# A change to a kernel

A Trainium2 kernel in raw Bass. Each change is traced through the code before it is run; then its result is given, and at the end why.

## The inputs

From the reference program:

~~~python
kernel_name = 'mk_gnn_preln_d4_gnn_r32_9aa2c1'
~~~

The reference program's inputs, by name, type and shape:

~~~text
x: float32 [3125, 256]
src: int32 [50000]
dst: int32 [50000]
edge_attr_5: float32 [50000, 5]
edge_weight: float32 [50000]
L0_gnn_edge_rep: float32 [6250, 256]
L0_gnn_W1: float32 [512, 256]
L0_gnn_g1: float32 [256]
L0_gnn_b1: float32 [256]
L0_gnn_W2a: float32 [256, 512]
L0_gnn_g2a: float32 [512]
L0_gnn_b2a: float32 [512]
L0_gnn_W2b: float32 [512, 256]
L0_gnn_g2b: float32 [256]
L0_gnn_b2b: float32 [256]
L0_gnn_epsilon: float32 []
L1_gnn_lin0_w: float32 [256, 256]
L1_gnn_lin0_b: float32 [256]
L1_gnn_conv_w: float32 [3, 256, 256]
L2_gnn_weight: float32 [256, 256]
L2_gnn_attn_l: float32 [4, 64]
L2_gnn_attn_r: float32 [4, 64]
L3_gnn_W1: float32 [256, 256]
L3_gnn_b1: float32 [256]
L3_gnn_W2: float32 [256, 256]
L3_gnn_b2: float32 [256]
L3_gnn_wa1: float32 [256]
L3_gnn_ba1: float32 [1]
L3_gnn_wa2: float32 [256]
L3_gnn_ba2: float32 [1]
~~~

## The kernel

This version passes the check below. Parts that the changes do not touch are left out, as marked.

~~~python
from contextlib import ExitStack
import concourse.bass as bass
from concourse import mybir
ALU = mybir.AluOpType
ACT = mybir.ActivationFunctionType
F32 = mybir.dt.float32
F32R = mybir.dt.float32r
BF16 = mybir.dt.bfloat16
F16 = mybir.dt.float16
U8 = mybir.dt.uint8
I32 = mybir.dt.int32
AX_X = mybir.AxisListType.X
# ... lines 13 to 15 left out
H = 256
NT = -(-N // P)
NP = NT * P
# ... lines 19 to 29 left out
NBAT = NCH // 8
KS = 416
NPASS = KS // 8
KQ = KS // 2
PAT = 17152
assert GRP * NG == NCH and NBAT * 8 == NCH and NPASS * 8 == KS and (NCH * P + NT * (P - 1)) // P <= KS
BN_EPS = 1e-5
SPARE = NP * LD
TINY = 1e-20
HEADS = 4
OC = H // HEADS
XW = H + 2 * HEADS
XE = H + HEADS
GROUPS = ((0, 4), (4, 3))
GROUPS_0 = ((0, 3), (3, 3), (6, 1))
UW = 2 * BLK
RING = 6
ROWS = 4
ALPHA = 0.9
VECS = (("g2a", 4), ("b2a", 4), ("g2b", 2), ("b2b", 2), ("lin0_b", 2), ("ab1", 2), ("wa1", 2))
V0 = {name: sum(n for _, n in VECS[:k]) for k, (name, _) in enumerate(VECS)}
LOADS = 6 + len(VECS) + 2
NPAIR = -(-NT // 2)
OUTT = 8
assert (NT - 1) % OUTT == 0
LG = 5
AHEAD = 1
DRAIN_AT = 3
NSPLIT = NT // LG
EARLY = 4
FRONT = ("ix", "base", "erT", "Q", "hT", "P", "mean")
FRONT_BANKS = (0, 4, 5, 6, 7)
SORT_G = EARLY + -(-NBAT // 3)
LEFT = (GRP - SORT_G) * NG
# ... lines 64 to 70 stand in the diff
TURN_LEAD = 2
TURN = 4
W3 = ((0, P), (P, P), (2 * P, P), (3 * P, BLK - 3 * P))
class Signal:
    def __init__(self, sem):
        self.sem, self.n, self.extra = sem, 0, 0
    def on(self, ins, by=1):
        ins.then_inc(self.sem, by)
        self.n += by
        return self.n + self.extra
def wait(eng, sem, value):
    if isinstance(value, int) and value <= 0:
        return
    eng.wait_ge(sem, value)
PASSES = ("agg0", "agg10", "agg11", "agg12", "agg3")
def groups_of(pi):
    return GROUPS_0 if pi == 0 else GROUPS
def units_of(pi):
    out = []
    for gi, (b0, nb) in enumerate(groups_of(pi)):
        if pi == 0:
            out += [(gi, t, (b,)) for t0 in range(0, NT, 2) for b in range(b0, b0 + nb) for t in range(t0, min(NT, t0 + 2))]
        else:
            out += [(gi, t, tuple(range(c, min(b0 + nb, c + 2)))) for t in range(NT) for c in range(b0, b0 + nb, 2)]
    return out
UNITS = [(pi, *u) for pi in range(5) for u in units_of(pi)]
FIRST = [min(q for q, u in enumerate(UNITS) if u[0] == pi) for pi in range(5)] + [len(UNITS)]
def unit_keys(q):
    pi, gi, _, blocks = UNITS[q]
    return [(groups_of(pi)[gi][0], j, b) for j in range(JH) for b in blocks]
def group_keys(pi, gi):
    return [k for q in range(FIRST[pi], FIRST[pi + 1]) if UNITS[q][1] == gi and UNITS[q][2] == NT - 1 for k in unit_keys(q)]
def group_start(pi, gi):
    return min(q for q in range(FIRST[pi], FIRST[pi + 1]) if UNITS[q][1] == gi)
# ... lines 105 to 146 left out
def gnn_kernel(nc, x, src, dst, edge_weight, edge_rep, W1, g1, b1, W2a, g2a, b2a, W2b, g2b, b2b,
# ... lines 148 to 168 left out
    with ExitStack() as ctx:
        def sb(name, shape, dt=F32):
            return ctx.enter_context(nc.sbuf_tensor(name, shape, dt))
        def sem(name):
            return ctx.enter_context(nc.semaphore(name))
# ... lines 174 to 176 left out
        tab_p = nc.dram_tensor("tab_p", (NP, H), F32).ap()
# ... lines 178 to 184 left out
        reg_at = -(-nc.sbuf_base // 32) * 32
        reg = sb("reg", [P, 6 * W_])
        def rounded(name, at, n):
            return nc.alloc_sbuf_tensor_at(name, [P, n], F32R, offset=reg_at + 4 * at)
        def typed(name, at, n, dt):
            return nc.alloc_sbuf_tensor_at(name, [P, n], dt, offset=at)
        def view(at, *dims):
            n = 1
            for d in dims:
                n *= d
            v = reg[:, at:at + n]
            if len(dims) == 1:
                return v
            if len(dims) == 2:
                return v.rearrange("p (a b) -> p a b", a=dims[0])
            return v.rearrange("p (a b c) -> p a b c", a=dims[0], b=dims[1])
        RA, RB, RC, RD, RE, RF = (k * W_ for k in range(6))
        x_nat = view(RA, NT, H)
        g_nat = view(RB, NT, H)
        gT = view(RC, JH, NP)
# ... lines 205 to 207 left out
        ring = [ring_t[:, k * UW:(k + 1) * UW] for k in range(RING)]
        zeros = ring_t[:, 0:BLK]
        R_AT = BLK
        L_AT = R_AT + NG * P
        LW = NG * (NG + 1) // 2 * P
        PAY2 = L_AT + LW
        assert PAY2 + 16 * NT <= RING * UW and NCH <= 16 * NT <= BLK
        cells_b = (ring_t[:, R_AT:R_AT + NG * P], view(6 * W_ - NG * P, NG * P))
        same = [typed(f"same{k}", ring_at + 4 * L_AT + 2 * k * LW, LW, BF16) for k in range(2)]
        S_AT = L_AT + LW // 2
        pos = ring_t[:, S_AT:S_AT + NCH]
        scan = [ring_t[:, S_AT + (1 + k) * NCH:S_AT + (2 + k) * NCH] for k in range(2)]
        masks = typed("masks", ring_at + 4 * (S_AT + 3 * NCH), 2 * NCH, U8)
        assert 4 * 3 * NCH + 2 * NCH <= 2 * LW
        pay2 = ring_t[:, PAY2:PAY2 + NCH]
        hw = [ring_t[:, o:o + 16 * NT].rearrange("p (k f) -> p k f", k=8) for o in (0, PAY2)]
        raw_src = view(RC, 4, P).bitcast(I32)
        raw_dst = view(RC + 4 * P, 4, P).bitcast(I32)
        raw_w = view(RC + 8 * P, 4, P)
        f_src, f_dst, cell_cp = view(RC + 12 * P, 4, P), view(RC + 16 * P, 4, P), view(RC + 20 * P, 4, P)
        q_nat, er_nat, erT = view(RD, NT, H), view(RE, NT, H), view(RF, JH, NP)
        q_low = rounded("q_low", RD, W_)
        en, en_odd = view(RD, NT, H), view(RB, NT, H)
        F0 = RE
        unit_at = F0
        unit_hot = [typed(f"unit_hot{k}", reg_at + 4 * unit_at + 2 * k * 8 * P, 8 * P, BF16) for k in range(2)]
        at = F0 + 8 * P
        hot_s = [typed(f"hot_s{k}", reg_at + 4 * at + 2 * k * BLK, KS, BF16) for k in range(8)]; at += 4 * BLK
        hot_l = [typed(f"hot_l{k}", reg_at + 4 * at + 4 * k * P, 2 * P, BF16) for k in range(8)]; at += 8 * P
        lane, slot = view(at, NCH), view(at + NCH, NCH); at += 2 * NCH
        int_a, int_b = view(at, NCH).bitcast(I32), view(at + NCH, NCH).bitcast(I32); at += 2 * NCH
        mean_row = view(at, H); at += H
        assert at <= F0 + W_
# ... lines 241 to 254 stand in the diff
        low = [view(at + k * P, P) for k in range(4)]
        dist0 = view(at + 4 * P, P)
        assert at + 5 * P <= 6 * W_ - NG * P
        zin = [view(F0 + 8 * H + k * 8 * H, 8, H) for k in range(3)]
        hot_d = [view(F0 + k * 8 * P, 8, P) for k in range(2)]
        var_t, mean_t = view(F0, H), view(F0 + H, H)
        uT, h2T, h3T = view(RD, JH, NP), view(RE, 2 * JH, NP), view(RD, JH, NP)
        lhs_at = ((RB, RE), (RB, RC), (RB, RC), (RB, RC), (RB, RE))
        DR = (NB - 1) * BLK
        rows_at = (tuple(RF + DR + k * UW for k in range(ROWS)),) * 4 + (
            (RF + LD, RF + LD + UW, RD + ROWS * UW, RD + (ROWS + 1) * UW),)
        assert DR + ROWS * UW <= W_ and LD + 2 * UW <= W_ and (ROWS + 2) * UW <= W_
        supT, x0T, dinv_row = view(RD, JH, NP), view(RE, JH, NP), view(RF, DR)
        gT2 = view(RF, JH, NP)
        xt_nat, xt_edge = view(RD, NT, XW), view(RD + NT * XW, NT, XE)
        mix = view(RD, NT, H)
        xiT, xj_nat, a1row = view(RD, JH, NP), view(RE, NT, H), view(RF, LD)
        att = [view(RD + k * UW, UW) for k in range(ROWS)]
        att_low = [rounded(f"att_low{k}", RD + k * UW, UW) for k in range(ROWS)]
        assert 16 * P <= DR
        outT = view(RC, JH, NP)
        w1 = sb("w1", [P, 2 * JH, H])
        w1_flat = w1[:, :, :].rearrange("p a b -> p (a b)")
        wts_at = -(-nc.sbuf_base // 32) * 32
        wts = sb("wts", [P, 8 * H + 2 * XW + 6 * H + 6 * H])
        def weight(at, a, b):
            return wts[:, at:at + a * b].rearrange("p (a b) -> p a b", a=a)
        w2a = weight(0, JH, 2 * H)
        w2b = weight(4 * H, 2 * JH, H)
        lin0 = weight(8 * H, JH, H)
        gatw = weight(10 * H, JH, XW)
        w31 = weight(10 * H + 2 * XW, JH, H)
        w32 = weight(12 * H + 2 * XW, JH, H)
# ... lines 288 to 299 left out
        cw4 = typed("cw4", wts_at + 4 * 8 * NCH, 4 * NCH, BF16)[:, :].rearrange("p (c f) -> p c f", f=4)
        assert 10 * NCH <= CONV
        turned = [view(RF, 4, 2 * P), view(RF + 8 * P, 4, 2 * P), weight(CONV, 4, 2 * P),
                  w1_flat.rearrange("p (a b) -> p a b", a=4)]
        assert len(turned) == TURN
        ix_c = wts[:, CONV:CONV + NCH].bitcast(I32)
        vals = wts[:, CONV + NCH:CONV + 3 * NCH].rearrange("p (c f) -> p c f", f=2)
        s_ix = w1_flat[:, 0:KS].bitcast(I32)
# ... lines 308 to 328 left out
        dinv = sb("dinv", [P, NT])
        a2 = sb("a2", [P, NT])
        epsc = sb("epsc", [P, 4])
        i_src, i_dst = base_i, tot[:, :].bitcast(I32)
        el = sb("el", [P, NT, HEADS])
        al = sb("al", [P, NT, HEADS])
        am = sb("am", [P, 2, NT])
        cnt = am[:, 1, :]
        banks = ctx.enter_context(nc.psum_tensor("banks", [P, 8 * 512], F32))
        ps = [banks[:, k * 512:(k + 1) * 512] for k in range(8)]
        deg_bank, tot_bank, stat_bank, sort_bank = ps[0], ps[1], ps[4], (ps[4], ps[5])
        mask, cols_ps = banks[:, 2 * 512:2 * 512 + NG * P], banks[:, 2 * 512 + NG * P:4 * 512]
        nb_ps, zacc = ps[2][:, 0:H], banks[:, 6 * 512:8 * 512]
        assert NG * P + P == 2 * 512
        def names(*given):
            return [sem(n) for n in given]
        memset_done, consts_ready, raw_ready, x_loaded, er_loaded, w_loaded, w1_loaded = names(
            "memset_done", "consts_ready", "raw_ready", "x_loaded", "er_loaded", "w_loaded", "w1_loaded")
        g_loaded, w1_signed, zeroed, conv_loaded = names(
            "g_loaded", "w1_signed", "zeroed", "conv_loaded")
        filled, drained_v, drained_a = names("filled", "drained_v", "drained_a")
        drained = {"V": drained_v, "A": drained_a}
        ln_var, ln_std, ln_scale, ln_out = names("ln_var", "ln_std", "ln_scale", "ln_out")
        centred, tables_stored, cells_ready_cp, cells_stored, raw_cvt = names(
            "centred", "tables_stored", "cells_ready_cp", "cells_stored", "raw_cvt")
        totals_ready, scanned, tables_ready = names("totals_ready", "scanned", "tables_ready")
        hot_ready, sorted_n, low_ready, dist_ready, hw_ready, deg_done = names(
            "hot_ready", "sorted_n", "low_ready", "dist_ready", "hw_ready", "deg_done")
        unit_ready, lanes_ready, q_high_ready, q_ready = names("unit_ready", "lanes_ready", "q_high_ready", "q_ready")
        same_ready, same_tot, cells_ready = names("same_ready", "same_tot", "cells_ready")
        turn_stored = [sem(f"turn_stored{k}") for k in range(TURN)]
        pair_full = [sem(f"pair_full{k}") for k in range(RING // 2)]
        r_loaded = [sem(f"r_loaded{k}") for k in range(2)]
        cell_added, pool_go = names("cell_added", "pool_go")
# ... lines 363 to 372 stand in the diff
        hotd_ready, msg_ready, m_sum, en_added = names("hotd_ready", "msg_ready", "m_sum", "en_added")
        ring_full = [sem(f"ring_full{k}") for k in range(RING)]
        ring_used, att_sig, att_mul = sem("ring_used"), sem("att_sig"), sem("att_mul")
        rows_high, rows_low = sem("rows_high"), sem("rows_low")
        lhs_in, lhs_high, lhs_low = sem("lhs_in"), sem("lhs_high"), sem("lhs_low")
        bnn_var, bnn_std, bnn_scale, bnn_relu = sem("bnn_var"), sem("bnn_std"), sem("bnn_scale"), sem("bnn_relu")
        sup_tail = sem("sup_tail")
        gat_w_ready, xt_stored, gi_ready, gat_loaded, l_stored, x_plus = names(
            "gat_w_ready", "xt_stored", "gi_ready", "gat_loaded", "l_stored", "x_plus")
        edge_l = [sem(f"edge_l{s}") for s in range(NSPLIT)]
        edge_x = [sem(f"edge_x{s}") for s in range(NSPLIT)]
        gi_cleared = sem("gi_cleared")
        exp_in, exp_out = sem("exp_in"), sem("exp_out")
        late_rows, xi_ready, xj_ready, out_t, stored = names("late_rows", "xi_ready", "xj_ready", "out_t", "stored")
        tail0, x_added = sem("tail0"), sem("x_added")
        def nat(d, rows=NP):
            return d[0:(NT - 1) * P].rearrange("(t p) c -> p t c", p=P)
        def cells_slot(g):
            return (0, g + 1) if g <= EARLY else (g % 2, (g - EARLY) // 2 + (1 if g % 2 else EARLY + 1))
        def same_slot(g):
            return 0 if g < EARLY else g % 2
        def cells_free(g):
            return NG * (g if g <= EARLY else g - 1 if g > EARLY + 1 else 0)
        def bcast(v, n):
            return v.unsqueeze(2).to_broadcast([v.shape[0], v.shape[1], n])
        def empty_bank(eng, g, also=()):
            eng.wait_ge(filled, g + 1)
            return ps[bank_of[g]]
        def tiles_of(key, per):
            return range(key[-1] * per, min(NT, key[-1] * per + per))
        used_by = [0]
        for u in UNITS:
            used_by.append(used_by[-1] + (u[2] < NT - 1))
        def unit_width(q):
            return len(UNITS[q][3]) * BLK
        def wait_unit_used(eng, q):
            pi, _, t, _ = UNITS[q]
            if t == NT - 1:
                eng.wait_ge(filled, number[PASSES[pi], unit_keys(q)[-1]] + 1)
            else:
                eng.wait_ge(ring_used, used_by[q + 1])
# ... lines 414 to 426 left out
        def wait_turned(eng):
            for k in range(TURN):
                eng.wait_ge(turn_stored[k], 32 * len(range(k, n_pairs, TURN)))
        lhs_r = {at: rounded(f"lhs_r{at // W_}", at, W_) for at in sorted({at for pair in lhs_at for at in pair})}
        rows_r = {at: rounded(f"rows_r{k}", at, UW) for k, at in enumerate(sorted({at for pair in rows_at for at in pair}))}
# ... lines 432 to 483 left out
        @block.sync
        def _(sp):
            sp.wait_ge(memset_done, 1)
            full = 3 * P * P
            for raw, dram in ((raw_dst, dst), (raw_src, src), (raw_w, edge_weight)):
                sp.dma_start(raw[:, 0:3, :], dram[0:full].rearrange("(b p e) -> p b e", p=P, e=P)).then_inc(raw_ready, 16)
                sp.dma_start(raw[0:ROWS_E - 3 * P, 3, :], dram[full:ROWS_E * P].rearrange("(p e) -> p e", e=P)).then_inc(raw_ready, 16)
                sp.dma_start(raw[ROWS_E - 3 * P:ROWS_E - 3 * P + 1, 3, 0:LAST_E],
                             dram[ROWS_E * P:E].unsqueeze(0)).then_inc(raw_ready, 16)
            sp.dma_start(absg[:, :], g1.unsqueeze(0).to_broadcast([P, H])).then_inc(g_loaded, 16)
            sp.dma_start(nb_row[:, :], b1.unsqueeze(0).to_broadcast([P, H])).then_inc(g_loaded, 16)
            sp.dma_start(epsc[:, 0:1], epsilon.unsqueeze(0).to_broadcast([P, 1])).then_inc(g_loaded, 16)
            sp.dma_start(w1[:, :, :], W1.rearrange("(j p) n -> p j n", p=P)).then_inc(w1_loaded, 16)
            sp.wait_ge(memset_done, 2)
            sp.dma_start(tab_p[N:NP], zeros[0:NP - N, 0:H]).then_inc(tables_stored, 16)
            wide = zeros.unsqueeze(1).to_broadcast([P, 2 * NB, BLK])
            for t in range(NT):
                sp.dma_start(pairs_rows[t * P:(t + 1) * P].rearrange("r (a b) -> r a b", a=2 * NB), wide).then_inc(zeroed, 16)
            sp.dma_start(pairs[SPARE:SPARE + NG * P].rearrange("(p a) o -> p (a o)", p=P), zeros[:, 0:2 * NG]).then_inc(zeroed, 16)
            sp.dma_start(weights_rows[LD:NP].rearrange("r (a b) -> r a b", a=NB), wide[0:NP - LD, 0:NB, :]).then_inc(zeroed, 16)
            sp.wait_ge(low_copied, 1)
            sp.dma_start(low_rows_d[0:3 * P].rearrange("(b p) e -> p b e", p=P),
                         low_sb[:, 0:3 * P].rearrange("p (b e) -> p b e", e=P)).then_inc(low_stored, 16)
            sp.dma_start(low_rows_d[3 * P:KS], low_sb[4 * P - KS:P, 3 * P:4 * P]).then_inc(low_stored, 16)
            sp.wait_ge(low_stored, 32)
            def load_cells(g):
                sp.wait_ge(same_ready, cells_free(g))
                k, _ = cells_slot(g)
                sp.dma_start(cells_b[k], cells[g * NG:(g + 1) * NG].rearrange("a e -> (a e)").unsqueeze(0).to_broadcast([P, NG * P])).then_inc(r_loaded[k], 16)
            def load_low(i):
                if i >= 2:
                    sp.wait_ge(oT_ready, i - 1)
                sp.dma_start(dr[i % 2][:, :], low_rows_d[8 * i:8 * i + 8].rearrange("a e -> (a e)").unsqueeze(0).to_broadcast([P, 8 * P])).then_inc(dr_loaded[i % 2], 16)
            def store_z(s):
# ... lines 518 to 524 stand in the diff
                if i + 2 < NPASS:
                    load_low(i + 2)
                store_z(2 * i)
                store_z(2 * i + 1)
# ... lines 529 to 536 stand in the diff
                    sp.wait_ge(stat_done, 1)
                if i >= 3:
                    sp.wait_ge(m_sum, 4 * (i - 2))
                sp.dma_start(zin[i % 3], zbuf[:, 8 * i:8 * i + 8, :]).then_inc(z_loaded[i % 3], 16)
            def load_unit(q):
                pi, _, t, blocks = UNITS[q]
                slot, full, _ = ring_slot(q)
                n, c0 = unit_width(q), blocks[0] * BLK
                if pi == 4:
                    if q < FIRST[4] + RING // 2:
                        wait_unit_used(sp, FIRST[4] - 1)
                    else:
                        sp.wait_ge(att_mul, q - FIRST[4] - RING // 2 + 1)
                elif q >= RING:
                    wait_unit_used(sp, q - RING)
                if pi in (0, 4):
                    sp.dma_start(slot[:, 0:2 * n], pairs_rows[t * P:(t + 1) * P, 2 * c0:2 * (c0 + n)]).then_inc(full, 16)
                else:
                    sp.dma_start(slot[:, 0:n], weights_rows[t * P:(t + 1) * P, c0:c0 + n]).then_inc(full, 16)
            def store_turned(q):
                _, _, t, (b,) = UNITS[q]
                if t % 2 == 0 and t < NT - 1:
                    return
                k, c0 = turn_slot(q), t // 2 * 2 * P
                n = min(2 * P, LD - c0)
                sp.wait_ge(drained_a, nth[number["turn", (q,)]])
                sp.dma_start(weights_rows[b * BLK:b * BLK + 3 * P, c0:c0 + n].rearrange("(i p) c -> p i c", p=P),
                             turned[k][:, 0:3, 0:n]).then_inc(turn_stored[k], 16)
                sp.dma_start(weights_rows[b * BLK + 3 * P:(b + 1) * BLK, c0:c0 + n],
                             turned[k][0:BLK - 3 * P, 3, 0:n]).then_inc(turn_stored[k], 16)
            def stream(pi):
                if pi == 1:
                    wait_turned(sp)
                    sp.dma_start(attn[:, 0, :], attn_l.rearrange("h d -> (h d)").unsqueeze(0).to_broadcast([P, H])).then_inc(gat_loaded, 16)
# ... lines 571 to 604 left out
            sp.wait_ge(filled, number["h3", (JH - 1, NB - 1)] + 1)
            sp.dma_start(ab2row, ab2.unsqueeze(0).to_broadcast([P, H])).then_inc(gat_loaded, 16)
            sp.dma_start(wa2row, wa2.unsqueeze(0).to_broadcast([P, H])).then_inc(gat_loaded, 16)
            stream(4)
            for k, t0 in enumerate(range(0, NT - 1, OUTT)):
                sp.wait_ge(drained_v, nth[number["back3", ((t0 + OUTT - 1) // 2,)]])
                sp.dma_start(out[t0 * P:(t0 + OUTT) * P].rearrange("(t p) c -> p t c", p=P),
                             x_nat[:, t0:t0 + OUTT, :]).then_inc(stored, 16)
            sp.wait_ge(drained_v, nth[number["back3", (NPAIR - 1,)]])
            sp.dma_start(out[(NT - 1) * P:(NT - 1) * P + 48], x_nat[0:48, NT - 1, :]).then_inc(stored, 16)
            sp.dma_start(out[(NT - 1) * P + 48:N], x_nat[48:LAST, NT - 1, :]).then_inc(stored, 16)
            sp.wait_ge(stored, 16 * ((NT - 1) // OUTT + 2))
        @block.gpsimd
        def _(pool):
            pool.memset(ident[:, :], 0.0).then_inc(consts_ready, 1)
            pool.memset(ones[:, :], 1.0).then_inc(consts_ready, 1)
            pool.wait_ge(consts_ready, 2)
            pool.affine_select(out=ident[:, :], in_=ident[:, :], compare_op=ALU.not_equal, fill=1.0,
                               base=0, pattern=[[-1, P]], channel_multiplier=1).then_inc(consts_ready, 1)
            pool.iota(cols[:, :], [[1, P]], base=0, channel_multiplier=0, allow_small_or_imprecise_dtypes=True).then_inc(consts_ready, 1)
            pool.affine_select(out=prior[:, :], in_=ones[:, :], compare_op=ALU.is_gt, fill=0.0,
                               base=0, pattern=[[-1, P]], channel_multiplier=1).then_inc(consts_ready, 1)
            pool.affine_select(out=after_p[:, :], in_=ones[:, :], compare_op=ALU.is_gt, fill=0.0,
                               base=0, pattern=[[1, P]], channel_multiplier=-1).then_inc(consts_ready, 1)
            pool.iota(steps[:, :], [[1, KS]], base=0, channel_multiplier=0, allow_small_or_imprecise_dtypes=True).then_inc(consts_ready, 1)
            pool.iota(my_row, [[0, 1]], base=0, channel_multiplier=1, allow_small_or_imprecise_dtypes=True).then_inc(consts_ready, 1)
            pool.iota(spare, [[P, NG]], base=SPARE, channel_multiplier=1, allow_small_or_imprecise_dtypes=True).then_inc(consts_ready, 1)
            pool.iota(k_col, [[P, 4]], base=0, channel_multiplier=1, allow_small_or_imprecise_dtypes=True).then_inc(consts_ready, 1)
            def add_cell(k):
                if k % NG == 0:
                    pool.wait_ge(cells_ready, k // NG + 1)
                    wait(pool, cell_added, 16 * k)
                    pool.sem_inc(pool_go, 1)
# ... lines 638 to 648 stand in the diff
            pool.wait_ge(s_ix_ready, 1)
            pool.wait_ge(tables_stored, 16 * 4)
            pool.sem_inc(pool_go, 1)
            done = C_FIRST
            for k in range(KS):
                gather(k)
                if k % C_EVERY == C_EVERY - 1:
                    add_cell(done)
                    done += 1
            for k in range(done, NE):
                add_cell(k)
            pool.memset(i_src[:, :], N).then_inc(gi_cleared, 1)
            pool.memset(i_dst[:, :], N).then_inc(gi_cleared, 1)
            pool.wait_ge(gi_cleared, 2)
            full = (NT - 1) * P
            for ix, dram in ((i_src, src), (i_dst, dst)):
                pool.dma_start(ix[:, 0:NT - 1], dram[0:full].rearrange("(t p) -> p t", p=P)).then_inc(gi_ready, 16)
                pool.dma_start(ix[0:LAST, NT - 1:NT], dram[full:N].unsqueeze(1)).then_inc(gi_ready, 16)
            pool.wait_ge(gi_ready, 64)
            pool.wait_ge(l_stored, 16)
            for s in range(NSPLIT):
                for t in range(s * LG, (s + 1) * LG):
                    pool.indirect_dma_start(el[:, t, :], None, tab_l,
                                            bass.IndirectOffsetOnAxis(ap=i_src[:, t:t + 1], axis=0)).then_inc(edge_l[s], 16)
                if s == 0:
                    pool.wait_ge(xt_stored, 16 * NSPLIT)
                for t in range(s * LG, (s + 1) * LG):
                    pool.indirect_dma_start(xt_edge[:, t, :], None, tab_x,
                                            bass.IndirectOffsetOnAxis(ap=i_dst[:, t:t + 1], axis=0)).then_inc(edge_x[s], 16)
            pool.wait_ge(ln_out, 4 * NT)
            pool.tensor_tensor(x_nat, x_nat, g_nat, ALU.add).then_inc(x_plus, 1)
        @block.scalar
        def _(act):
# ... lines 682 to 736 left out
            def load_cells(g):
                wait(act, same_ready, cells_free(g))
                k, _ = cells_slot(g)
                act.dma_start(cells_b[k], cells[g * NG:(g + 1) * NG].rearrange("a e -> (a e)").unsqueeze(0).to_broadcast([P, NG * P])).then_inc(r_loaded[k], 16)
            load_rows(er_nat, edge_rep[0:N], er_loaded)
            act.wait_ge(cells_stored, 32)
            load_cells(0)
            for g in range(-(-NT // 4)):
                ts = tiles_of((g,), 4)
                for j in range(JH):
                    bank = empty_bank(act, number["erT", (j, g)])
                    emptied(act.activation(erT[:, j, ts[0] * P:(ts[-1] + 1) * P], bank[:, 0:len(ts) * P], ACT.Copy))
            load_cells(1)
            copy_pairs("Q", q_nat)
            layernorm(0, stage="hT", dest=gT)
            load_cells(2)
            copy_pairs("P", g_nat)
            load_cells(3)
            load_cells(5)
            act.wait_ge(centred, 1)
            act.dma_start(nat(tab_p), g_nat[:, 0:NT - 1, :]).then_inc(tables_stored, 16)
            act.dma_start(tab_p[(NT - 1) * P:(NT - 1) * P + 48], g_nat[0:48, NT - 1, :]).then_inc(tables_stored, 16)
            act.dma_start(tab_p[(NT - 1) * P + 48:N], g_nat[48:LAST, NT - 1, :]).then_inc(tables_stored, 16)
            load_cells(4)
            for i in range(NBAT):
                act.wait_ge(unit_ready, i + 1)
                for c in range(8 * i, 8 * i + 8):
                    wait(act, sorted_n, c - 7)
                    h, u = hot_l[c % 8], unit_hot[i % 2][:, c % 8 * P:(c % 8 + 1) * P]
                    act.activation(h[:, 0:P], u, ACT.Copy, scale=pay1[:, c:c + 1])
                    act.activation(h[:, P:2 * P], u, ACT.Copy, scale=pay2[:, c:c + 1]).then_inc(lanes_ready, 1)
                if i % 3 == 0:
                    load_cells(EARLY + i // 3 + 2)
                if i == 30:
                    act.wait_ge(centred, 2)
                    act.wait_ge(tables_stored, 16 * 4)
                    act.activation(lhs_r[RB][:, :], q_nat, ACT.Copy).then_inc(q_high_ready, 1)
# ... lines 774 to 780 stand in the diff
                        wait(act, deg_done, c - 3)
                        act.activation(low[c % 4], dist[c % 2], ACT.Relu, bias=1.0, scale=-1.0).then_inc(low_ready, 1)
            act.wait_ge(g_loaded, 48)
            act.wait_ge(bn_var, 1)
            act.activation(var_t, var_t, ACT.Sqrt).then_inc(bn_std, 1)
            act.wait_ge(deg_var, 1)
            act.activation(sc[:, 1, :], sc[:, 0, :], ACT.Sqrt).then_inc(deg_std, 1)
            act.activation(gT[:, :, :], gT[:, :, :], ACT.Identity, scale=epsc[:, 3:4]).then_inc(gT_scaled, 1)
            def high_lhs(pi, s, dest, got):
                act.wait_ge(lhs_in, lhs_step(pi, s))
                act.activation(dest, got, ACT.Copy).then_inc(lhs_high, 1)
            def high_step(pi, s):
                ts = slice(s * LG, (s + 1) * LG)
                got = en if pi == 0 else view(lhs_at[pi][1], NT, H)
                high_lhs(pi, s, lhs_split(pi, 0)[:, ts, :], got[:, ts, :])
            def high_pass(pi, skip):
                for q in range(FIRST[pi] + skip, FIRST[pi + 1]):
                    high_rows(q)
            def turn_out(q):
                t, k = UNITS[q][2], turn_slot(q)
                if t % 2 == 0:
                    wait(act, turn_stored[k], 32 * (pair_no[q] // TURN))
                bank = empty_bank(act, number["turn", (q,)])
                n = min(P, LD - t * P)
                emptied(act.activation(turned[k][:, :, t % 2 * P:t % 2 * P + n],
                                       bank.rearrange("p (i c) -> p i c", i=4)[:, :, 0:n], ACT.Copy))
            for q in range(FIRST[1]):
                if q % ROWS == 0 and q // ROWS < NSPLIT:
                    high_step(0, q // ROWS)
                high_rows(q)
                if q >= TURN_LEAD:
                    turn_out(q - TURN_LEAD)
            for q in range(FIRST[1] - TURN_LEAD, FIRST[1]):
                turn_out(q)
# ... lines 815 to 882 left out
        def _(pe):
            def open_bank(g):
                if prev_of[g] is not None:
                    pe.wait_ge(drained[plan[prev_of[g]][2]], nth[prev_of[g]])
                return ps[bank_of[g]]
# ... lines 888 to 952 left out
            def dense(pi):
# ... lines 954 to 956 left out
                for q in range(FIRST[pi], FIRST[pi + 1]):
# ... lines 958 to 967 left out
                    for j in range(JH):
                        lhs = [lhs_split(pi, part)[:, t, j * P:(j + 1) * P] for part in range(2)]
                        for part, rows in ((0, high), (0, low), (1, high)):
                            for b in blocks:
# ... lines 972 to 974 left out
                                bank = open_bank(g) if first else ps[bank_of[g]]
# ... lines 976 to 981 left out
            def group_totals(g):
                s = same[same_slot(g)]
                wait(pe, cells_ready, g)
# ... lines 985 to 1021 left out
            for i in range(NBAT):
# ... lines 1023 to 1029 left out
                if i == 0:
                    pe.wait_ge(tile_col, 1)
                    for b in range(4):
                        m = pe.matmul(ps[7][:, b * P:(b + 1) * P], t_col[:, b:b + 1].to_broadcast([P, P]), ident[:, :],
# ... lines 1034 to 1038 left out
            for b, o in enumerate((0, P, 2 * P, KS - P)):
                m = pe.transpose(ps[6][:, b * P:(b + 1) * P], s_low[:, o:o + P], ident[:, :])
# ... lines 1041 to 1052 left out
            def add_q(q):
                if q >= 2:
                    pe.wait_ge(z_ready, q - 1)
                if q % 4 == 0:
                    pe.wait_ge(oT_ready, q // 4 + 1)
                for k in (2 * q, 2 * q + 1):
                    for part in (q_high, q_lo):
                        m = pe.matmul(ps[4 + q % 2][:, k % 2 * H:(k % 2 + 1) * H], oT[q // 4 % 2][:, k % 8 * P:(k % 8 + 1) * P],
                                      part[:, bass.ds(tiles[k], 1), :], start=part is q_high, stop=part is q_lo)
# ... lines 1062 to 1078 left out
            for q in (KQ - 2, KQ - 1):
                if q in TESTED:
                    group_totals(TESTED[q])
            pe.wait_ge(z_acc, KQ + 1)
            for part in range(2):
                for k in range(2):
                    o = (2 * part + k) * H
                    m = pe.matmul(stat_bank[:, part * H:(part + 1) * H], ones[:, :], zsum[:, o:o + H], start=(k == 0), stop=(k == 1))
            m.then_inc(stat_done, 1)
            pe.wait_ge(abs_a, 1)
            for j in range(JH):
                m = pe.transpose(ps[5][:, j * P:(j + 1) * P], absg[:, j * P:(j + 1) * P], ident[:, :])
            m.then_inc(a_cols, 1)
            for i in range(NPASS):
                pe.wait_ge(hotd_ready, i + 1)
                pe.wait_ge(msg_ready, i + 1)
                for q in range(4 * i, 4 * i + 4):
                    wait(pe, en_added, 2 * (q - 3))
                    for k in (2 * q, 2 * q + 1):
                        m = pe.matmul(ps[4 + q % 4][:, k % 2 * H:(k % 2 + 1) * H], hot_d[i % 2][:, k % 8, :], zin[i % 3][:, k % 8, :],
# ... lines 1099 to 1147 left out
        def _(v):
            step = Signal(ctx.enter_context(nc.semaphore("dve_step")))
            loop_signals = [step]
            def do(ins):
                v.wait_ge(step.sem, step.on(ins))
# ... lines 1153 to 1228 left out
            def equal_cells(g, k):
                b, n = cells_slot(g)
                if k == 0:
                    v.wait_ge(r_loaded[b], 16 * n)
                    wait(v, same_tot, g if g <= EARLY else g - 1)
# ... lines 1234 to 1249 left out
            for t in range(NT):
                wait(v, totals_ready, t - 1)
# ... lines 1252 to 1308 left out
            def one_hots(i):
                wait(v, lanes_ready, 8 * (i - 1))
                v.tensor_tensor(unit_hot[i % 2][:, :].rearrange("p (k e) -> p k e", k=8), cols_ps.unsqueeze(1).to_broadcast([P, 8, P]),
                                bcast(lane[:, 8 * i:8 * i + 8], P), ALU.is_equal).then_inc(unit_ready, 1)
                for c in range(8 * i, 8 * i + 8):
                    wait(v, sorted_n, c - 7)
# ... lines 1315 to 1318 left out
            equal_group(3)
            def degree_rows(i):
                wait(v, deg_done, 8 * (i - 1))
                cs, h = slice(8 * i, 8 * i + 8), hw[i % 2]
                do(v.tensor_tensor(h[:, :, NT:2 * NT], cols_ps[:, 0:NT].unsqueeze(1).to_broadcast([P, 8, NT]), bcast(t_hi[:, cs], NT),
                                   ALU.is_equal))
                v.tensor_tensor(h[:, :, 0:NT], h[:, :, NT:2 * NT], bcast(t_w[:, cs], NT), ALU.mult).then_inc(hw_ready, 1)
            for i in range(NBAT):
                one_hots(i)
                if i % 3 == 0:
                    equal_group(EARLY + i // 3)
                if i == 33:
                    v.wait_ge(q_high_ready, 1)
                    v.tensor_tensor(q_low[:, :], q_nat.rearrange("p t c -> p (t c)"), lhs_r[RB][:, :].bitcast(F32), ALU.subtract).then_inc(q_ready, 1)
                if i == 0:
                    group_cells(EARLY - 1)
                if i % 3 == 1:
                    group_cells(EARLY + i // 3)
            if NBAT % 3 == 1:
                group_cells(SORT_G - 1)
            v.wait_ge(sorted_n, NCH)
            t_int = tmp_s[0].bitcast(I32)
            do(v.tensor_scalar(t_int, sort_bank[0][:, 0:KS].bitcast(I32), 16, None, ALU.logical_shift_right))
            do(v.tensor_scalar(tmp_s[1], t_int, -float(PAT), None, ALU.add))
            do(v.tensor_scalar(tmp_s[0], tmp_s[1], 0.0, float(N + PAT), ALU.is_lt, ALU.mult))
            v.tensor_tensor(s_ix, tmp_s[0], tmp_s[1], ALU.add).then_inc(s_ix_ready, 1)
            v.tensor_scalar(s_low, sort_bank[1][:, 0:KS], -1.0, None, ALU.add).then_inc(s_low_ready, 1)
            v.wait_ge(tile_row, 1)
            v.tensor_copy(tile_ix[0:1, :], ps[7][0:1, 0:KS]).then_inc(tile_ready, 1)
            v.wait_ge(low_T, 1)
            v.tensor_copy(low_sb[:, :], ps[6][:, :]).then_inc(low_copied, 1)
            v.wait_ge(zeroed, 16 * (NT + 2))
            def destination_T(i):
                v.wait_ge(dr_loaded[i % 2], 16 * (i // 2 + 1))
# ... lines 1353 to 1365 stand in the diff
                if q == 0:
                    v.tensor_copy(zacc2, z_both(0)).then_inc(z_acc, 1)
                    return
                v.wait_ge(z_acc, q)
                v.tensor_tensor(zacc2, zacc2, z_both(q), ALU.add).then_inc(z_acc, 1)
            destination_T(0)
            for i in range(NPASS):
                if i + 1 < NPASS:
                    destination_T(i + 1)
                if i < NBAT:
                    degree_rows(i)
                for q in range(4 * i, 4 * i + 4):
                    add_z(q)
                    if q >= 2:
                        sum_z(q - 2)
                    if q - 4 in TESTED:
                        group_cells(TESTED[q - 4])
                    for n in TESTS[q]:
                        equal_cells(SORT_G + n // NG, n % NG)
            sum_z(KQ - 2)
            sum_z(KQ - 1)
            v.wait_ge(z_acc, KQ)
            v.tensor_copy(zsum, zacc).then_inc(z_acc, 1)
            v.memset(en, 0.0)
            v.memset(en_odd, 0.0)
            for q in range(KQ - 4, KQ):
# ... lines 1392 to 1397 stand in the diff
            do(max_zero(var_t))
            v.tensor_scalar(var_t, var_t, BN_EPS, None, ALU.add).then_inc(bn_var, 1)
            v.wait_ge(deg_done, NCH)
            do(v.tensor_copy(cnt, deg_bank[:, NT:2 * NT]))
            do(v.tensor_scalar(dinv[:, :], deg_bank[:, 0:NT], 0.0, None, ALU.is_gt))
            do(v.tensor_tensor(sc[:, 2, :], deg_bank[:, 0:NT], dinv[:, :], ALU.mult))
            do(v.tensor_tensor(sc[:, 2, :], sc[:, 2, :], dinv[:, :], ALU.subtract))
            v.tensor_scalar(sc[:, 0, :], sc[:, 2, :], 1.0, None, ALU.add).then_inc(deg_var, 1)
            v.wait_ge(bn_std, 1)
            do(v.reciprocal(var_t, var_t))
            do(v.tensor_tensor(absg[:, :], absg[:, :], var_t, ALU.mult))
            v.tensor_scalar(absg[:, :], absg[:, :], TINY, None, ALU.max).then_inc(abs_a, 1)
            v.wait_ge(abs_a, 1)
            do(v.reciprocal(var_t, absg[:, :]))
            do(v.tensor_tensor(nb_row[:, :], nb_row[:, :], var_t, ALU.mult))
            do(v.tensor_tensor(nb_row[:, :], mean_t, nb_row[:, :], ALU.subtract))
            do(v.tensor_copy(nb_ps, nb_row[:, :]))
            v.wait_ge(deg_std, 1)
            do(v.reciprocal(sc[:, 2, :], sc[:, 1, :]))
            do(v.tensor_tensor(dinv[:, :], dinv[:, :], sc[:, 2, :], ALU.mult))
            v.wait_ge(a_cols, 1)
            do(v.tensor_scalar(neg_a[:, :], ps[5][:, 0:H].rearrange("p (j c) -> p j c", j=JH)[:, :, 0], -1.0, None, ALU.mult))
            def destinations(i):
                wait(v, m_sum, 4 * (i - 1))
                v.tensor_tensor(hot_d[i % 2], cols_ps.unsqueeze(1).to_broadcast([P, 8, P]), bcast(s_low[:, 8 * i:8 * i + 8], P),
                                ALU.is_equal).then_inc(hotd_ready, 1)
            def messages(i):
                v.wait_ge(z_loaded[i % 3], 16 * (i // 3 + 1))
                v.tensor_tensor(zin[i % 3], zin[i % 3], nb_ps.unsqueeze(1).to_broadcast([P, 8, H]),
                                ALU.max).then_inc(msg_ready, 1)
            destinations(0)
            messages(0)
            for i in range(NPASS):
                if i + 1 < NPASS:
# ... lines 1432 to 1437 left out
                for k in range(8 * i, 8 * i + 8):
                    q = k // 2
                    v.wait_ge(m_sum, q + 1)
                    wait(v, en_added, k - 1)
                    at_t = (en, en_odd)[k % 2][:, bass.ds(tiles[k % 8], 1), :]
                    v.tensor_tensor(at_t, at_t, ps[4 + q % 4][:, k % 2 * H:(k % 2 + 1) * H].unsqueeze(1), ALU.add).then_inc(en_added, 1)
# ... lines 1444 to 1449 left out
            def low_step(pi, s):
                ts = slice(s * LG, (s + 1) * LG)
                low_lhs(pi, s, ts, (en if pi == 0 else view(lhs_at[pi][1], NT, H))[:, ts, :])
# ... lines 1453 to 1655 left out
~~~

## The check

Each version is built for the chip and then run in the instruction-level simulator with its race detector on. The run must end, and the outputs must be finite and agree with the reference within bounds. A version can fail by a data race, a semaphore race, a deadlock, NaN or inf, wrong values, a read of memory that it has not written, or a refusal by the build. The simulator fills memory that was never written with NaN and refuses most reads of bytes that still belong to an earlier tile. The race detector takes semaphore waits and drains, with what follows from them, as order. Queue order serves between TensorE's matmuls and transposes, except in the row-tile case below; on another engine it does not order a compute instruction's write after an earlier compute instruction's read, whatever the distance. It also counts as data races, when nothing orders them, two engines on one PSUM bank and 32-partition quadrant, reads included; two matmuls from different row tiles of one tiling mode into one bank and quadrant; and two Pool instructions in which different Q7 cores both read or both write the same 16 partitions, the cores being counted from each operand's start partition. A wait on an engine's compute instruction covers its earlier compute instructions. Most reads of SBUF or PSUM bytes last written under another tensor's name are refused, padding included.

## Change 1, to the kernel above

~~~diff
--- before.py
+++ after.py
@@ -64,7 +64,7 @@
 TESTS = [range(q * LEFT // KQ, (q + 1) * LEFT // KQ) for q in range(KQ)]
 TESTED = {q: SORT_G + n // NG for q in range(KQ) for n in TESTS[q] if n % NG == NG - 1}
 assert len(TESTED) == GRP - SORT_G
-ZS, SQ = 8, 4
+ZR, SQ = 12, 4
 C_FIRST = 19 * NG
 C_EVERY = 4
 TURN_LAG = 1
@@ -241,14 +241,14 @@
         tmp_s = [view(at + k * KS, KS) for k in range(2)]; at += 2 * KS
         low_sb = typed("low_sb", reg_at + 4 * at, 4 * P, BF16); at += 2 * P
         assert at <= F0 + 11264
-        gp = view(F0, 8, H)
-        Z_AT = F0 + 8 * H
-        zz = [view(Z_AT + k * 2 * H, 2 * H) for k in range(ZS)]
-        zsq = [view(Z_AT + (ZS + k) * 2 * H, 2 * H) for k in range(SQ)]
-        assert (ZS + SQ) * 2 * H <= 24 * H
+        zz = [view(F0 + k * 2 * H, 2 * H) for k in range(ZR)]
+        zsq = [view(F0 + (ZR + k) * 2 * H, 2 * H) for k in range(SQ)]
+        z_all = typed("z_all", reg_at + 4 * F0, 56 * H, F32)
+        assert (ZR + SQ) * 2 * H <= 32 * H and ZR % 2 == 0
         def z_both(q):
-            return view(Z_AT + q % ZS * 2 * H, 2, (ZS + q % SQ - q % ZS) * 2 * H)[:, :, 0:2 * H]
-        zsum = view(F0, 4 * H)
+            at, step = q % ZR * 2 * H, (ZR + q % SQ - q % ZR) * 2 * H
+            return z_all[:, at:at + 2 * step].rearrange("p (a b) -> p a b", a=2)[:, :, 0:2 * H]
+        zsum = view(F0 + 24 * H, 4 * H)
         dr = [typed(f"dr{k}", reg_at + 4 * (F0 + 32 * H) + 2 * k * 8 * P, 8 * P, BF16) for k in range(2)]
         oT = [rounded(f"oT{k}", F0 + 36 * H + k * 8 * P, 8 * P) for k in range(2)]
         at = F0 + 44 * H
@@ -363,10 +363,13 @@
         tile_col, tile_row, tile_ready = names("tile_col", "tile_row", "tile_ready")
         s_low_ready, s_ix_ready, low_T, low_copied, low_stored = names(
             "s_low_ready", "s_ix_ready", "low_T", "low_copied", "low_stored")
-        gathered = [sem(f"gathered{k}") for k in range(8)]
+        gathered = [sem(f"gathered{k}") for k in range(ZR)]
         dr_loaded = [sem(f"dr_loaded{k}") for k in range(2)]
         oT_ready, zq_done, z_ready, sq_ready, z_acc = names("oT_ready", "zq_done", "z_ready", "sq_ready", "z_acc")
-        z_stored = [sem(f"z_stored{k}") for k in range(ZS // 2)]
+        z_stored = [sem(f"z_stored{k}") for k in range(ZR // 2)]
+        def wait_z_stored(eng):
+            for k in range(ZR // 2):
+                eng.wait_ge(z_stored[k], 32 * len(range(k, KQ // 2, ZR // 2)))
         stat_done, bn_var, bn_std, edge_bn, deg_var, deg_std, abs_a, a_cols, gT_scaled = names(
             "stat_done", "bn_var", "bn_std", "edge_bn", "deg_var", "deg_std", "abs_a", "a_cols", "gT_scaled")
         z_loaded = [sem(f"z_loaded{k}") for k in range(3)]
@@ -518,7 +521,7 @@
                 sp.wait_ge(z_ready, 2 * s + 2)
                 for q in (2 * s, 2 * s + 1):
                     sp.dma_start(zbuf[:, 2 * q:2 * q + 2, :],
-                                 zz[q % ZS].rearrange("p (a c) -> p a c", c=H)).then_inc(z_stored[s % (ZS // 2)], 16)
+                                 zz[q % ZR].rearrange("p (a c) -> p a c", c=H)).then_inc(z_stored[s % (ZR // 2)], 16)
             load_low(0)
             load_low(1)
             for i in range(NPASS):
@@ -529,8 +532,7 @@
                 for q in range(4 * i, 4 * i + 4):
                     if TESTED.get(q, GRP) + 2 < GRP:
                         load_cells(TESTED[q] + 2)
-            for s in range(ZS // 2):
-                sp.wait_ge(z_stored[s], 32 * len(range(s, KQ // 2, ZS // 2)))
+            wait_z_stored(sp)
             sp.wait_ge(z_acc, KQ)
             for i in range(NPASS):
                 if i == 2:
@@ -638,11 +640,13 @@
                 pool.indirect_dma_start(pairs, bass.IndirectOffsetOnAxis(ap=ix_c[:, k:k + 1], axis=0),
                                         vals[:, k, :], None, compute_op=ALU.add).then_inc(cell_added, 16)
             def gather(k):
-                if k >= 8 and k % 2 == 0:
-                    pool.wait_ge(z_ready, (k - 8) // 2 + 1)
+                q = k // 2
+                if q >= ZR and k % 2 == 0:
+                    pool.wait_ge(z_acc, q - ZR + 1)
+                    pool.wait_ge(z_stored[(q - ZR) // 2 % (ZR // 2)], 32 * (q // ZR))
                     pool.sem_inc(pool_go, 1)
-                pool.indirect_dma_start(gp[:, k % 8, :], None, tab_p,
-                                        bass.IndirectOffsetOnAxis(ap=s_ix[:, k:k + 1], axis=0)).then_inc(gathered[k % 8], 16)
+                pool.indirect_dma_start(zz[q % ZR][:, k % 2 * H:(k % 2 + 1) * H], None, tab_p,
+                                        bass.IndirectOffsetOnAxis(ap=s_ix[:, k:k + 1], axis=0)).then_inc(gathered[q % ZR], 16)
             pool.wait_ge(zeroed, 16 * (NT + 2))
             for k in range(C_FIRST):
                 add_cell(k)
@@ -774,7 +778,7 @@
             for i in range(NPASS):
                 for q in range(4 * i, 4 * i + 4):
                     act.wait_ge(z_ready, q + 1)
-                    act.activation(zsq[q % SQ], zz[q % ZS], ACT.Square).then_inc(sq_ready, 1)
+                    act.activation(zsq[q % SQ], zz[q % ZR], ACT.Square).then_inc(sq_ready, 1)
                     for c in (2 * q, 2 * q + 1) if i < NBAT else ():
                         act.activation(dist[c % 2], cols[:, :], ACT.Abs, bias=t_nlo[:, c:c + 1]).then_inc(dist_ready, 1)
                         act.wait_ge(dist_ready, c + 1)
@@ -1353,13 +1357,9 @@
                 wait(v, zq_done, 4 * (i - 1))
                 v.tensor_scalar(oT[i % 2][:, :], dr[i % 2][:, :], my_row, None, ALU.is_equal).then_inc(oT_ready, 1)
             def add_z(q):
-                for k in (2 * q, 2 * q + 1):
-                    v.wait_ge(gathered[k % 8], 16 * (k // 8 + 1))
+                v.wait_ge(gathered[q % ZR], 32 * (q // ZR + 1))
                 v.wait_ge(zq_done, q + 1)
-                wait(v, z_stored[q // 2 % (ZS // 2)], 32 * (q // ZS))
-                k = 2 * q % 8
-                v.tensor_tensor(zz[q % ZS], ps[4 + q % 2],
-                                gp[:, k:k + 2, :].rearrange("p a c -> p (a c)"), ALU.add).then_inc(z_ready, 1)
+                v.tensor_tensor(zz[q % ZR], ps[4 + q % 2], zz[q % ZR], ALU.add).then_inc(z_ready, 1)
             zacc2 = zacc.rearrange("p (a b) -> p a b", a=2)
             def sum_z(q):
                 v.wait_ge(sq_ready, q + 1)
@@ -1392,6 +1392,7 @@
                 if q in TESTED:
                     group_cells(TESTED[q])
             v.wait_ge(stat_done, 1)
+            wait_z_stored(v)
             do(v.tensor_scalar(mean_t, stat_bank[:, 0:H], 1.0 / E, None, ALU.mult))
             do(v.tensor_tensor(var_t, mean_t, mean_t, ALU.mult))
             do(v.scalar_tensor_tensor(var_t, stat_bank[:, H:2 * H], 1.0 / E, var_t, ALU.mult, ALU.subtract))
~~~

### Trace

1. The diff, hunk by hunk.
- Constants: `ZS = 8` becomes `ZR = 12`; `SQ = 4` stays.
- Layout: `gp` goes. `zz` (12 slots of 512 words) starts at `F0`, `zsq` follows at `F0 + 24 * H`. A new tensor `z_all` of `56 * H` words aliases the region at `F0`, and `z_both` reads through it. `zsum` moves to `F0 + 24 * H`.
- Semaphores: 12 `gathered`, 6 `z_stored`, helper `wait_z_stored`.
- `store_z`: slot `q % ZR`, semaphore `s % 6`.
- SP: the final waits go through the helper.
- Pool `gather`: writes straight into `zz[q % ZR]`, waits on `z_acc` and `z_stored`, increments `gathered[q % ZR]`.
- ACT: the Square reads `zz[q % ZR]`.
- `add_z`: in place, one `gathered` wait; the `z_stored` wait and the `gp` read go.
- DVE: `wait_z_stored(v)` before `mean_t`.

2. Numbers. `H = 256`, `KS = 416`, `KQ = 208`, `NPASS = 52`. In words from `F0`: `zz` covers 0 to 6144, `zsq` 6144 to 8192, `dr` starts at `32 * H = 8192`. The assert reads 16 × 512 = 8192 ≤ 8192 and holds. `z_all` is placed at `F0` with `alloc_sbuf_tensor_at`, 14336 words, so it reserves nothing new. It ends inside `reg` only if the region reaches that far; `W_` is left out, and after `F0 = RE` come `RE` and `RF` alone. Semaphores grow by 4 + 2 = 6. The Trainium skill, Trainium Kernel Development and Optimization, gives 256 per core; the total cannot be formed from the printed lines.

3. Under which name are `zz` and `zsq` written? Both are `view(...)`, which returns `reg[:, at:at + n]`, a slice of the tensor `reg`. The writers:
- Pool: `indirect_dma_start(zz[q % ZR][:, k % 2 * H:(k % 2 + 1) * H], ...)`, name `reg`.
- DVE: `v.tensor_tensor(zz[q % ZR], ps[4 + q % 2], zz[q % ZR], ALU.add)`, name `reg`.
- ACT: `act.activation(zsq[q % SQ], zz[q % ZR], ACT.Square)`, name `reg`.

4. Under which name are they read in `sum_z`? Before the change `z_both` returned `view(...)`, so `reg` was both written and read. Now it returns `z_all[:, at:at + 2 * step]...`, and `z_all = typed("z_all", ...)` is a tensor of its own from `nc.alloc_sbuf_tensor_at`. Running `z_both`:
- q = 0: at 0, step 12 × 512 = 6144; blocks 0 to 512 (`zz[0]`) and 6144 to 6656 (`zsq[0]`).
- q = 11: at 5632, step (12 + 3 − 11) × 512 = 2048; second block at 7680, `zsq[3]`.
- q = 207: 207 % 12 = 3, 207 % 4 = 3; at 1536, step 6144; second block at 7680; slice end 13824 ≤ 14336.

The addresses are right and in bounds. Does any line write these bytes as `z_all`? The name is new with this diff and occurs twice in it: its definition and `z_both`. `z_both` is used only as an input, in `v.tensor_copy(zacc2, z_both(0))` and `v.tensor_tensor(zacc2, zacc2, z_both(q), ALU.add)`. So nothing writes under `z_all`. The first call, `sum_z(0)` at q = 2 of pass 0, reads words 0 to 512, last written by `add_z(0)` under `reg`, and words 6144 to 6656, last written by the Square under `reg`. The check refuses most reads of bytes last written under another tensor's name. This read comes on every schedule.

5. Can the kernel's other aliases excuse it? `q_low` is written as `q_low[:, :]`; `lhs_r[RB]` is written by ACT as `lhs_r[RB][:, :]` and read as `lhs_r[RB][:, :].bitcast(F32)`; `low_sb`, `dr`, `oT` and `unit_hot` are written and read under their own names. Each alias has a writer of its own name, and `z_all` has none. The finding of step 4 stands.

6. Does anything break before `sum_z(0)`? The first gathers (k = 0 to 23) have no slot wait and write words 0 to 6144 after `pool.wait_ge(s_ix_ready, 1)`. Earlier tenants there include `unit_hot` (0 to 1024), then `hot_s`, `hot_l`, `lane`, `slot`, `int_a`, `int_b`, `mean_row`. DVE passes `v.wait_ge(sorted_n, NCH)` before it signals `s_ix_ready`. The PE sort matmuls that read `hot_s` and `hot_l` are therefore complete, and the ACT reads of `unit_hot` lie behind `lanes_ready`, whose PE wait is left out. DVE's own reads of `lane` precede the instruction that signals `s_ix_ready`, and a wait on that instruction covers them. The DVE lines after it (`s_low`, `tile_ix`, `low_sb`) touch `tmp_s`, `low_sb` and neighbours; the offsets at which those start are left out, so an overlap with the wider gather range cannot be tested. No printed line shows a fault here.

7. Slot reuse in `gather`. For q = 12, k = 24: `z_acc ≥ 1` and `z_stored[0] ≥ 32`. `sum_z(0)` gives `z_acc = 1` and itself waits `sq_ready ≥ 1`, covering both the DVE and ACT readers of slot 0. `store_z(0)` stores q = 0, 1 and adds 32 to `z_stored[0]`. For q = 25: slot 1, earlier tenant q = 13, s = 6, semaphore `13 // 2 % 6 = 0`, value 32 × 2 = 64, reached after s = 0 and s = 6. For q = 207: tenant 195, s = 97, semaphore 1, value 32 × 17 = 544; s = 1, 7, …, 97 is 17 stores. The counts agree, and the odd k follows the same waits on the Pool queue.

8. `gathered`. `add_z(q)` waits 32 × (q // 12 + 1): 32 for q = 0, 64 for q = 12, 576 on `gathered[3]` for q = 207, which is 18 uses of two DMAs. The Trainium skill, DMA: Bandwidth & Descriptors, warns that two DMAs in flight on one semaphore can fill a partial count; this wait takes the full sum of both, and the next round is issued only after `z_acc ≥ q − 11`, which follows `add_z` of the previous tenant. The removed `z_stored` wait is replaced by the chain store → gather → `gathered`.

9. Deadlock? Gather q needs `sum_z(q − 12)`, issued after `add_z(q − 10)`, and the store of pair (q − 12) // 2, needing `z_ready` up to q − 10. Both lie well behind `add_z(q)`. No cycle forms among these waits.

10. Operands and tail. `add_z` has one PSUM input and one SBUF input; the Trainium skill, PSUM — Partial Sum Buffer, allows one PSUM tensor input. `zsum` now covers `zsq[0]` and `zsq[1]`, written after `v.wait_ge(z_acc, KQ)`, when all sums and Squares are done. `var_t` and `mean_t` overlay `zz[0]`; `wait_z_stored(v)` orders them after the last stores (18 stores, 576, on semaphores 0 and 1; 544 on the rest). `zin[2]` overlays `zsum` and keeps `sp.wait_ge(stat_done, 1)` at i = 2.

11. Weighing. The waits in steps 7 to 10 close, and no printed line fails at build or before the third trip of the q loop. The one certain fault is in step 4: `v.tensor_copy(zacc2, z_both(0))` reads through `z_all` bytes that `add_z(0)` and the Square last wrote under `reg`. An overlap of the first gathers with left-out offsets is only possible and ranks below it. The forecast is that the build goes through and the simulator refuses this read as one of bytes belonging to another tensor.

Verdict before the run: it reads memory that it has not written, or goes out of bounds (chance of passing: 6 in 100).

### Result

The version read memory that it had not written, or went out of bounds.

~~~text
RuntimeError: Attempt to read data for sbuf tensor z_all_73 (id: 32) accessed memory that's potentially conflicting with
  - reg (line 171, 
~~~

## Trying a fix

Step 4 found this fault. The sbuf tensor `z_all_73` is the alias that `z_both` reads. The cut second line names `reg` (line 171), under which the gathers, `add_z` and the Square wrote. Both blocks must be read through `reg`, inside its bounds.

~~~diff
--- before.py
+++ after.py
@@ -244,9 +244,8 @@
         zz = [view(F0 + k * 2 * H, 2 * H) for k in range(ZR)]
         zsq = [view(F0 + (ZR + k) * 2 * H, 2 * H) for k in range(SQ)]
-        z_all = typed("z_all", reg_at + 4 * F0, 56 * H, F32)
         assert (ZR + SQ) * 2 * H <= 32 * H and ZR % 2 == 0
         def z_both(q):
             at, step = q % ZR * 2 * H, (ZR + q % SQ - q % ZR) * 2 * H
-            return z_all[:, at:at + 2 * step].rearrange("p (a b) -> p a b", a=2)[:, :, 0:2 * H]
+            return view(F0 + at + 2 * H - step, 2, step)[:, :, step - 2 * H:step]
         zsum = view(F0 + 24 * H, 4 * H)
         dr = [typed(f"dr{k}", reg_at + 4 * (F0 + 32 * H) + 2 * k * 8 * P, 8 * P, BF16) for k in range(2)]
~~~

The two rows of `view` now end with the wanted blocks: `F0 + at` and `F0 + at + step`, both of `2 * H` words. The slice starts at lowest 5632 words before `F0`, inside `reg` as `RD` and earlier regions precede it, and ends by `F0 + 8192`. Writers and reader share one name. The unused front of each row is not accessed. The remaining risk is a hidden overlap of the early gathers with `low_sb` or a neighbour whose offset is left out. Chance of passing: 85 in 100.

The patched version passed the check.

The pass confirms the name mismatch. Addresses, values and waits are those of change 1, so the patch only quiets the check, and by the code a chip would do the same either way (not run on a chip). The try's "must be read through `reg`" is too strong: slicing `zz` and `zsq` from `z_all` would also give writers and reader one name. Nothing of the change is given up.

## Why change 1 failed

The deciding rule is the check's own: most reads of bytes last written under another tensor's name, this one among them, are refused, whatever the addresses and waits.

Before the change `z_both` returned a `view` of `reg`, the tensor through which the writers go, so the same `sum_z` lines passed.

By the code only the checker objects: the addresses were right, and `v.wait_ge(sq_ready, q + 1)` orders the read after both writers (not run on a chip).

The trace in hindsight. Step 4 decided it, with the right cause; the counts in steps 4, 7, 8 and 10 recount correctly.

Step 6 is inexact in "The DVE lines after it … touch `tmp_s`": the three lines that it lists name `s_low`, `tile_ix` and `low_sb`, and the last printed read of `tmp_s` is the instruction that signals `s_ix_ready`. Its "the offsets at which those start are left out" is too wide: `tmp_s` and `low_sb` start from the `at` that follows `mean_row`, printed in terms of `BLK` and `NCH`, whose values are left out. The same holds for "left-out offsets" in step 11 and, as far as it means `low_sb`, for "whose offset is left out" in the try.

Steps 2 and 6 rested in part on left-out values and waits; step 5's "Each alias has a writer" covers aliases whose writers are left out.

The build accepted `z_all` and the six added semaphores. The patched version keeps the gather range and waits, so the possible overlap of step 6 raised nothing in the simulator.

To carry over. When a change adds a tensor placed with `alloc_sbuf_tensor_at` over an existing one, find for each read, under the new name or the old, the name under which its bytes were last written. If the two names differ, this check refuses most such reads even where addresses and waits are right; the alias here, only read by `sum_z` over bytes written under the old name, is one such case.
